# A change to a kernel

A Trainium2 kernel in raw Bass. Each change is traced through the code before it is run; then its result is given, and at the end why.

## The kernel

This version passes the check below.

~~~python
from contextlib import ExitStack
import concourse.bass as bass
from concourse import mybir
F32 = mybir.dt.float32
F32R = mybir.dt.float32r
ALU = mybir.AluOpType
ACT = mybir.ActivationFunctionType
AX = mybir.AxisListType
P = 128
BANK = 512
LN_EPS = 1e-5
RMS_EPS = 1e-6
class Signal:
    def __init__(self, sem, step=1):
        self.sem, self.step, self.count = sem, step, 0
    def next(self):
        self.count += self.step
        return (self, self.count)
class Lane:
    def __init__(self):
        self.items = []
    def do(self, emit, after=(), done=None):
        value = done.next() if done is not None else None
        self.items.append((emit, tuple(after), value))
        return value
    def hold(self, sig, value):
        self.items.append((None, ((sig, value),), None))
    def issue(self, eng):
        passed = {}
        for emit, after, value in self.items:
            for sig, need in after:
                if passed.get(id(sig), 0) < need:
                    eng.wait_ge(sig.sem, need)
                    passed[id(sig)] = need
            if emit is None:
                continue
            ins = emit(eng)
            if value is not None:
                ins.then_inc(value[0].sem, value[0].step)
        self.items = []
def interleave(*lists):
    live = [[g, n, 0] for g, n in lists if g is not None]
    while live:
        live.sort(key=lambda x: x[2] / x[1])
        g = live[0]
        g[2] += 1
        try:
            next(g[0])
        except StopIteration:
            live.pop(0)
def macaron(nc, a, out):
    x_dram = a["L0_attn_hidden_states"]
    B, S, D = x_dram.shape
    NT = S // P
    KC = D // P
    L = a["L0_ffn_Wdown"].shape[1]
    E = a["L0_ffn_We"].shape[0]
    H, HD = 16, D // 16
    G = 8
    GD = D // G
    T8 = P // HD
    NR = 32
    CR = NR // 2
    HQ = P // GD
    NHG = G // HQ
    assert S == BANK and KC == 2 and 2 * L == P and T8 == 8 and HD == 16 and HQ == 4
    ctx = ExitStack()
    with ctx:
        def sem(name, step=1):
            return Signal(ctx.enter_context(nc.semaphore(name)), step)
        def sbt(scope, name, shape, dt=F32):
            return scope.enter_context(nc.sbuf_tensor(name, shape, dt))
        PE, DVE, SCA, POOL, SP = Lane(), Lane(), Lane(), Lane(), Lane()
        s_pe, s_dve, s_act, s_pool = sem("s_pe"), sem("s_dve"), sem("s_act"), sem("s_pool")
        s_x = [sem(f"s_x{b}", 16) for b in range(B)]
        s_w = [sem(f"s_w{n}", 16) for n in range(30)]
        s_out = sem("s_out", 16)
        def pe(emit, after=()):
            return PE.do(emit, after, s_pe)
        def dve(emit, after=()):
            return DVE.do(emit, after, s_dve)
        def act(emit, after=()):
            return SCA.do(emit, after, s_act)
        def pool(emit, after=()):
            return POOL.do(emit, after, s_pool)
        psum = ctx.enter_context(nc.psum_tensor("psum", [P, 8, BANK], F32))
        bank_read = [[] for _ in range(8)]
        X = sbt(ctx, "X", [P, B, NT, D])
        ident = sbt(ctx, "ident", [P, P])
        mask8 = sbt(ctx, "mask8", [P, T8])
        half_neg = sbt(ctx, "half_neg", [P, 8])
        row1 = sbt(ctx, "row1", [2, 1])
        ones2f = sbt(ctx, "ones2f", [2, P])
        ones2 = sbt(ctx, "ones2", [2, P], F32R)
        wq = sbt(ctx, "wq", [P, 2, KC, D], F32R)
        wo = sbt(ctx, "wo", [P, 2, KC, D], F32R)
        wd = sbt(ctx, "wd", [P, 2, KC, 2 * L], F32R)
        wu = sbt(ctx, "wu", [P, 2, 2 * D], F32R)
        wg = sbt(ctx, "wg", [P, 2, KC, E], F32R)
        NB = D + 2 * D + D + E + D
        BQ, BU, BO, BG, BV = 0, D, 3 * D, 4 * D, 4 * D + E
        bias = sbt(ctx, "bias", [2, NB], F32R)
        gam = sbt(ctx, "gam", [P, 2, KC])
        bdn = sbt(ctx, "bdn", [P, 1])
        abq = sbt(ctx, "abq", [P, 2, KC])
        with ExitStack() as scope:
            n_w = [0]
            def load(dst, src, columns=False):
                s = s_w[n_w[0]]
                n_w[0] += 1
                return SP.do(lambda e: e.dma_start(dst, src, allow_slow_non_contiguous=columns), (), s)
            for b in range(2):
                SP.do(lambda e, b=b: e.dma_start(X[:, b, :, :], x_dram[b].rearrange("(p i) d -> p i d", i=NT)), (), s_x[b])
            raw_q = sbt(scope, "raw_q", [P, KC, D])
            raw_o = sbt(scope, "raw_o", [P, KC, D])
            raw_d = sbt(scope, "raw_d", [P, KC, 2, L])
            raw_u = sbt(scope, "raw_u", [P, 2 * D])
            raw_g = sbt(scope, "raw_g", [P, KC, E])
            raw_b = sbt(scope, "raw_b", [2, NB])
            bhi = sbt(scope, "bhi", [2, NB], F32R)
            t_q = load(raw_q[:, :, :], a["L0_ffn_Wq"].rearrange("(k c) n -> c k n", c=P))
            t_d = [load(raw_d[:, :, r, :], a["L0_ffn_Wdown"].rearrange("(k c) n -> c k n", c=P)) for r in range(2)]
            t_u = [load(raw_u[r * L:(r + 1) * L, :], a["L0_ffn_Wup"]) for r in range(2)]
            t_b = []
            for at, name in ((BQ, "L0_ffn_bq"), (BU, "L0_ffn_bup"), (BO, "L0_ffn_bo"), (BG, "L0_ffn_bg"), (BV, "L0_attn_bv")):
                src = a[name]
                for r in range(2):
                    t_b.append(load(raw_b[r:r + 1, at:at + src.shape[0]], src.rearrange("(o n) -> o n", o=1)))
            t_gam = [load(gam[:, n, :], a[name].rearrange("(k c) -> c k", c=P), True)
                     for n, name in enumerate(("L0_ffn_gamma1", "L0_ffn_gamma2"))]
            t_abq = [load(abq[:, n, :], a[name].rearrange("(k c) -> c k", c=P), True)
                     for n, name in enumerate(("L0_attn_bq", "L0_attn_bk"))]
            t_bdn = [load(bdn[r * L:(r + 1) * L, :], a["L0_ffn_bdown"].rearrange("(n o) -> n o", o=1)) for r in range(2)]
            t_o = load(raw_o[:, :, :], a["L0_ffn_Wo"].rearrange("(k c) n -> c k n", c=P))
            t_g = load(raw_g[:, :, :], a["L0_ffn_Wg"].rearrange("(k c) n -> c k n", c=P))
            for b in range(2, B):
                SP.do(lambda e, b=b: e.dma_start(X[:, b, :, :], x_dram[b].rearrange("(p i) d -> p i d", i=NT)), (), s_x[b])
            SCA.do(lambda e: e.preload_act_table_set("natural_log_exp_and_others"))
            t = pool(lambda e: e.memset(ident[:, :], 0.0))
            t_id = pool(lambda e: e.affine_select(out=ident[:, :], in_=ident[:, :], compare_op=ALU.not_equal, fill=1.0,
                                                  base=0, pattern=[[-1, P]], channel_multiplier=1), [t])
            pool(lambda e: e.memset(half_neg[:, :], -0.5))
            t_1 = pool(lambda e: e.memset(ones2f[:, :], 1.0))
            dve(lambda e: e.tensor_reduce(mask8[:, :], ident[:, :].rearrange("p (t c) -> p t c", t=T8), AX.X, ALU.add), [t_id])
            t_r = dve(lambda e: e.tensor_copy(row1[:, :], ident[0:2, 1:2]), [t_id])
            dve(lambda e: e.tensor_copy(ones2[:, :], ones2f[:, :]), [t_1])
            def split(dst_hi, dst_lo, src, landed):
                th = act(lambda e: e.activation(dst_hi, src, ACT.Copy), landed)
                dve(lambda e: e.tensor_tensor(dst_lo, src, dst_hi.bitcast(F32), ALU.subtract), [th, *landed])
            split(wq[:, 0], wq[:, 1], raw_q[:, :, :], [t_q])
            split(wd[:, 0], wd[:, 1], raw_d[:, :, :, :].rearrange("p k r l -> p k (r l)"), t_d)
            split(wu[:, 0], wu[:, 1], raw_u[:, :], t_u)
            t = act(lambda e: e.activation(bhi[:, :], raw_b[:, :], ACT.Copy), t_b)
            t = dve(lambda e: e.tensor_scalar(bhi[:, :], bhi[:, :].bitcast(F32), row1[:, 0:1], None, ALU.mult), [t, t_r])
            dve(lambda e: e.tensor_tensor(bias[:, :], raw_b[:, :], bhi[:, :].bitcast(F32), ALU.subtract), [t])
            split(wo[:, 0], wo[:, 1], raw_o[:, :, :], [t_o])
            split(wg[:, 0], wg[:, 1], raw_g[:, :, :], [t_g])
            for sig, value in (*t_gam, *t_abq, *t_bdn):
                SP.hold(sig, value)
            with nc.Block() as block:
                _issue(block, PE, DVE, SCA, POOL, SP)
        def stats(row, mv, rs, raw, width_rms):
            for i in range(NT):
                t = dve(lambda e, i=i: e.bn_stats(raw[:, i, :], X[:, row, i, :]), x_ready[row])
            for i in range(NT):
                t = dve(lambda e, i=i: e.bn_aggr(mv[:, i, :], raw[:, i, :]), [t])
            var = mv[:, :, 1]
            t = pool(lambda e: e.tensor_scalar(rs[:, 3, :], var, LN_EPS, None, ALU.add), [t])
            t = pool(lambda e: e.tensor_tensor(rs[:, 0, :], rs[:, 3, :], half_neg[:, 0:NT], ALU.pow), [t])
            if width_rms:
                t = pool(lambda e: e.tensor_tensor(rs[:, 3, :], var, rs[:, 0, :], ALU.mult), [t])
                t = pool(lambda e: e.tensor_tensor(rs[:, 3, :], rs[:, 3, :], rs[:, 0, :], ALU.mult), [t])
                t = pool(lambda e: e.tensor_scalar(rs[:, 3, :], rs[:, 3, :], RMS_EPS, None, ALU.add), [t])
                t = pool(lambda e: e.tensor_tensor(rs[:, 1, :], rs[:, 3, :], half_neg[:, 0:NT], ALU.pow), [t])
                t = pool(lambda e: e.tensor_tensor(rs[:, 2, :], rs[:, 1, :], rs[:, 0, :], ALU.mult), [t])
            return t
        def transposed_split(src, hl, bank, k, gamma, ready, hl_free):
            for i in range(NT):
                t = pe(lambda e, i=i: e.transpose(psum[:, bank, i * P:(i + 1) * P], src[:, i, k * P:(k + 1) * P], ident[:, :]),
                       [*ready, *bank_read[bank]])
            hi, lo, ps = hl[:, 0, k, :], hl[:, 1, k, :], psum[:, bank, :]
            th = act(lambda e: e.activation(hi, ps, ACT.Copy, scale=gamma), [t, *hl_free])
            tl = dve(lambda e: e.scalar_tensor_tensor(out=lo, in0=ps, scalar=gamma, in1=hi.bitcast(F32),
                                                      op0=ALU.mult, op1=ALU.subtract), [th])
            bank_read[bank] = [tl]
            return [th, tl], t
        def product(out_ap, terms, after, bias_at=None, width=0):
            if bias_at is not None:
                terms = [*terms, (ones2[:, :], bias[:, bias_at:bias_at + width])]
            for n, (l, r) in enumerate(terms):
                t = pe(lambda e, l=l, r=r, n=n: e.matmul(out_ap, l, r, start=(n == 0), stop=(n == len(terms) - 1)),
                       after if n == 0 else ())
            return t
        def three(hl, i, w):
            cols = slice(i * P, (i + 1) * P)
            return [(hl[:, x, k, cols], w[:, y, k]) for k in range(KC) for x, y in ((0, 0), (1, 0), (0, 1))]
        x_ready = [[(s_x[b], 16)] for b in range(B)]
        def ffn(tag):
            with ExitStack() as scope:
                def sb(name, shape, dt=F32):
                    return sbt(scope, f"{name}{tag}", shape, dt)
                raw = sb("bn_raw", [P, NT, 6])
                mv = [sb(f"mv{n}", [P, NT, 2]) for n in range(3)]
                rs = [sb(f"rs{n}", [P, 4, NT]) for n in range(3)]
                xs = sb("xs", [P, NT, D])
                hT = sb("hT", [P, 2, KC, S], F32R)
                la = sb("la", [P, S], F32R)
                qc = [sb(f"qc{n}", [P, NR * H + H]) for n in range(3)]
                kvc = [sb(f"kvc{n}", [P, NR, 2, HD]) for n in range(3)]
                kvx = [sb(f"kvx{n}", [P, CR, 2, T8, HD]) for n in range(2)]
                ex = [sb(f"ex{n}", [P, BANK]) for n in range(2)]
                mx = [sb(f"mx{n}", [P, NR]) for n in range(2)]
                sm = [sb(f"sm{n}", [P, NR]) for n in range(2)]
                rc = [sb(f"rc{n}", [P, NR]) for n in range(3)]
                at = [sb(f"at{n}", [P, CR * H + H]) for n in range(2)]
                on = [sb(f"on{n}", [P, BANK]) for n in range(2)]
                ot = [sb(f"ot{n}", [P, 2, D]) for n in range(2)]
                oT = sb("oT", [P, 2, KC, S], F32R)
                x1 = sb("x1", [P, NT, D])
                xs2 = sb("xs2", [P, NT, D])
                ssq = [sb(f"ssq{n}", [P, NT]) for n in range(2)]
                rms = [sb(f"rms{n}", [P, NT]) for n in range(2)]
                h2 = [sb(f"h2{n}", [P, 2, KC, S], F32R) for n in range(2)]
                gl = sb("gl", [P, NT, E])
                gs = sb("gs", [P, 3, NT])
                gate = [sb(f"gate{n}", [P, NT, E]) for n in range(2)]
                y = sb("y", [P, 4, D])
                we = sb("we", [P, 2, KC, E, D], F32R)
                s_we = [sem(f"s_we{tag}{k}", 16) for k in range(KC)]
                t_we = []
                for k in range(KC):
                    raw_e = kvx[1][:, k * CR // KC:(k + 1) * CR // KC].rearrange("p r w t d -> p (r w t d)").rearrange(
                        "p (e n) -> p e n", e=E)
                    t = SP.do(lambda e, k=k, raw_e=raw_e: e.dma_start(
                        raw_e, a["L0_ffn_We"][:, k * P:(k + 1) * P, :].rearrange("e c n -> c e n")), (), s_we[k])
                    th = act(lambda e, k=k, raw_e=raw_e: e.activation(we[:, 0, k], raw_e, ACT.Copy), [t])
                    t_we.append(dve(lambda e, k=k, raw_e=raw_e: e.tensor_tensor(
                        we[:, 1, k], raw_e, we[:, 0, k].bitcast(F32), ALU.subtract), [th]))
                for q in qc:
                    t_pad = pool(lambda e, q=q: e.memset(q[:, NR * H:], 0.0))
                for q in at:
                    t_pad = pool(lambda e, q=q: e.memset(q[:, CR * H:], 0.0))
                free = {("kvx", 1): t_we}
                ready = {}
                singles = [5, 6, 7]
                turn = [0, 0]
                def single():
                    turn[0] += 1
                    return singles[turn[0] % 3]
                def front(s):
                    m, r = mv[s % 3], rs[s % 3]
                    t = stats(s, m, r, raw, True)
                    ready["rs", s] = t
                    yield
                    for i in range(NT):
                        tx = dve(lambda e, i=i: e.tensor_scalar(xs[:, i, :], X[:, s, i, :], m[:, i, 0:1], r[:, 2, i:i + 1],
                                                                ALU.subtract, ALU.mult), [t, *free.get("xs", [])])
                    yield
                    hs = []
                    for k in range(KC):
                        tt, tp = transposed_split(xs, hT, single(), k, gam[:, 0, k:k + 1], [tx], free.get("hT", []))
                        hs += tt
                        free["xs"] = [tp]
                        yield
                    b = single()
                    terms = [(wd[:, y_, k, :], hT[:, x_, k, :]) for k in range(KC) for x_, y_ in ((0, 0), (1, 0), (0, 1))]
                    t = product(psum[:, b, :], terms, [*hs, *bank_read[b]])
                    yield
                    tm = act(lambda e: e.activation(la[:, :], psum[:, b, :], ACT.Identity, bias=bdn[:, 0:1]), [t, *free.get("la", [])])
                    up = slice(L, 2 * L)
                    tl = dve(lambda e: e.scalar_tensor_tensor(out=la[up, :], in0=psum[up, b, :], scalar=bdn[up, 0:1],
                                                              in1=la[up, :].bitcast(F32), op0=ALU.add, op1=ALU.subtract), [tm])
                    bank_read[b] = [tl]
                    for p in range(NT // 2):
                        n = (2 * s + p) % 3
                        bq = single()
                        for i in (2 * p, 2 * p + 1):
                            t = product(psum[:, bq, (i % 2) * D:(i % 2 + 1) * D], three(hT, i, wq), [*hs, *bank_read[bq]], BQ, D)
                        src = psum[:, bq, :].rearrange("p (b h d) -> p h b d", b=2, h=H)
                        dst = qc[n][:, 0:NR * H].rearrange("p (r h) -> p h r", h=H)
                        tq = dve(lambda e, src=src, dst=dst: e.transpose(dst, src), [t, *free.get(("qc", n), [])])
                        bank_read[bq] = [tq]
                        yield
                        for i in (2 * p, 2 * p + 1):
                            terms = [(la[:, i * P:(i + 1) * P], wu[:, y_, :]) for y_ in (0, 1)]
                            bk = 3 + i % 2
                            t = product(psum[:, bk, :], terms, [tl, *bank_read[3], *bank_read[4]], BU, 2 * D)
                        kv = psum[:, 3:5, :].rearrange("p b (g w d) -> p w b g d", w=2, d=HD)
                        src_k = kv[:, 0].rearrange("p b g d -> p g b d")
                        src_v = kv[:, 1].rearrange("p b g d -> p d b g")
                        fr = [t, *free.get(("kvc", n), [])]
                        dst = kvc[n][:, :, 0, :].rearrange("p r h -> p h r")
                        dve(lambda e, s_=src_k, dst=dst: e.transpose(dst, s_), fr)
                        dst = kvc[n][:, :, 1, :].rearrange("p r h -> p h r")
                        tk = dve(lambda e, s_=src_v, dst=dst: e.transpose(dst, s_), fr)
                        bank_read[3] = bank_read[4] = [tk]
                        ready["qkv", 2 * s + p] = [tq, tk]
                        yield
                    free["hT"] = free["la"] = [t]
                def expand(c):
                    pr, half = c // 2, c % 2
                    src = kvc[pr % 3][:, half * CR:(half + 1) * CR, :, :].rearrange("p r w d -> p (r w) d")
                    dst = kvx[c % 2][:, :, :, :, :].rearrange("p r w t d -> p (r w) t d")
                    fr = [*ready["qkv", pr], *free.get(("kvx", c % 2), [])]
                    toks = {}
                    for t8 in range(T8):
                        o, m = dst[:, :, t8, :], mask8[:, t8:t8 + 1]
                        who = EXPAND[t8]
                        if who == "V":
                            toks[who] = dve(lambda e, o=o, m=m: e.tensor_scalar(o, src, m, None, ALU.mult), fr)
                        elif who == "A":
                            toks[who] = act(lambda e, o=o, m=m: e.activation(o, src, ACT.Copy, scale=m), fr)
                        else:
                            toks[who] = pool(lambda e, o=o, m=m: e.tensor_scalar(o, src, m, 1.0, ALU.mult, ALU.mult), fr)
                    free["kvc", pr % 3] = [*free.get(("kvc", pr % 3), []), *toks.values()] if half else list(toks.values())
                    ready["kvx", c] = list(toks.values())
                def scores(c):
                    pr, half = c // 2, c % 2
                    b = single()
                    q, kx = qc[pr % 3], kvx[c % 2]
                    for r in range(CR):
                        j, a4 = r % 4, r // 4
                        at0 = (half * CR + r) * H
                        t = pe(lambda e, r=r, j=j, a4=a4, at0=at0: e.matmul(
                            psum[32 * j:32 * j + 32, b, a4 * P:(a4 + 1) * P], q[:, at0:at0 + 32], kx[:, r, 0, :, :],
                            start=True, stop=True), [*ready["kvx", c], *bank_read[b], t_pad])
                    free["qc", pr % 3] = [t]
                    e_, m_, s_, r_ = ex[c % 2], mx[c % 2], sm[c % 2], rc[c % 3]
                    ps = psum[:, b, :].rearrange("p (t g) -> p t g", g=H)
                    ev = e_[:, :].rearrange("p (t g) -> p t g", g=H)
                    t = dve(lambda e: e.tensor_reduce(m_[:, :], ps, AX.X, ALU.max), [t])
                    t = dve(lambda e: e.tensor_tensor(ev, ps, m_[:, :].unsqueeze(2).to_broadcast([P, NR, H]), ALU.subtract),
                            [t, *free.get(("ex", c % 2), [])])
                    bank_read[b] = [t]
                    t = act(lambda e: e.activation(e_[:, :], e_[:, :], ACT.Exp, scale=float(HD) ** -0.5), [t])
                    ready["ex", c] = [t]
                    t = dve(lambda e: e.tensor_reduce(s_[:, :], ev, AX.X, ALU.add), [t])
                    t = dve(lambda e: e.reciprocal(r_[:, :], s_[:, :]), [t])
                    ready["rc", c] = [t]
                def turn_probs(c):
                    b = single()
                    for a4 in range(4):
                        t = pe(lambda e, a4=a4: e.transpose(psum[:, b, a4 * P:(a4 + 1) * P], ex[c % 2][:, a4 * P:(a4 + 1) * P],
                                                            ident[:, :]), [*ready["ex", c], *bank_read[b]])
                    free["ex", c % 2] = [t]
                    src = psum[:, b, :].rearrange("p (r h) -> p r h", h=32)[:, :, 0:H]
                    dst = at[c % 2][:, 0:CR * H].rearrange("p (r h) -> p r h", h=H)
                    t = act(lambda e: e.activation(dst, src, ACT.Copy), [t, *free.get(("at", c % 2), [])])
                    bank_read[b] = [t]
                    ready["at", c] = [t]
                def attend(c):
                    b = single()
                    for r in range(CR):
                        j, a4 = r % 4, r // 4
                        t = pe(lambda e, r=r, j=j, a4=a4: e.matmul(
                            psum[32 * j:32 * j + 32, b, a4 * P:(a4 + 1) * P], at[c % 2][:, r * H:r * H + 32],
                            kvx[c % 2][:, r, 1, :, :], start=True, stop=True), [*ready["at", c], *bank_read[b], t_pad])
                    free["at", c % 2] = free["kvx", c % 2] = [t]
                    ps = psum[:, b, :].rearrange("p (t d) -> p t d", d=HD)
                    ov = on[c % 2][:, :].rearrange("p (t d) -> p t d", d=HD)
                    t = dve(lambda e: e.tensor_tensor(ov, ps, rc[c % 3][:, :].unsqueeze(2).to_broadcast([P, NR, HD]), ALU.mult),
                            [t, *ready["rc", c], *free.get(("on", c % 2), [])])
                    bank_read[b] = [t]
                    ready["on", c] = [t]
                def turn_out(pr):
                    for half in range(2):
                        for a4 in range(4):
                            t = pe(lambda e, a4=a4, half=half: e.transpose(
                                psum[:, 3 + half, a4 * P:(a4 + 1) * P], on[half][:, a4 * P:(a4 + 1) * P], ident[:, :]),
                                [*ready["on", 2 * pr + half], *bank_read[3], *bank_read[4]])
                        free["on", half] = [t]
                    src = psum[:, 3:5, :].rearrange("p w (r h) -> p h (w r)", h=32)[:, 0:H, :]
                    dst = ot[pr % 2][:, :, :].rearrange("p b (h d) -> p h b d", h=H)
                    t = dve(lambda e: e.transpose(dst, src), [t, *free.get(("ot", pr % 2), [])])
                    bank_read[3] = bank_read[4] = [t]
                    ready["ot", pr] = [t]
                def tokens_attend(s):
                    c0 = 4 * s
                    for c in range(c0, c0 + 4):
                        expand(c)
                        yield
                        scores(c)
                        yield
                        turn_probs(c)
                        yield
                        attend(c)
                        yield
                        if c % 2:
                            turn_out(c // 2)
                        yield
                def back(s):
                    m, r = mv[s % 3], rs[s % 3]
                    hs = []
                    for k in range(KC):
                        b = single()
                        for i in range(NT):
                            pr = 2 * s + i // 2
                            t = pe(lambda e, i=i, pr=pr, k=k, b=b: e.transpose(
                                psum[:, b, i * P:(i + 1) * P], ot[pr % 2][:, i % 2, k * P:(k + 1) * P], ident[:, :]),
                                [*ready["ot", pr], *bank_read[b]])
                        hi, lo = oT[:, 0, k, :], oT[:, 1, k, :]
                        th = act(lambda e, hi=hi, b=b: e.activation(hi, psum[:, b, :], ACT.Copy), [t, *free.get("oT", [])])
                        tl = dve(lambda e, hi=hi, lo=lo, b=b: e.tensor_tensor(lo, psum[:, b, :], hi.bitcast(F32), ALU.subtract), [th])
                        bank_read[b] = [tl]
                        hs += [th, tl]
                    free["ot", 0] = free["ot", 1] = [t]
                    for i in range(NT):
                        tx = dve(lambda e, i=i: e.tensor_scalar(x1[:, i, :], X[:, s, i, :], m[:, i, 0:1], r[:, 0, i:i + 1],
                                                                ALU.subtract, ALU.mult), [ready["rs", s], *free.get("x1", [])])
                    yield
                    for p in range(NT // 2):
                        b = single()
                        for i in (2 * p, 2 * p + 1):
                            t = product(psum[:, b, (i % 2) * D:(i % 2 + 1) * D], three(oT, i, wo), [*hs, *bank_read[b]], BO, D)
                        v = x1[:, 2 * p:2 * p + 2, :].rearrange("p i d -> p (i d)")
                        t = dve(lambda e, v=v, b=b: e.tensor_tensor(v, psum[:, b, :], v, ALU.add), [t, tx])
                        bank_read[b] = [t]
                        for i in (2 * p, 2 * p + 1):
                            tq = act(lambda e, i=i: e.activation(xs2[:, i, :], x1[:, i, :], ACT.Square,
                                                                 accum_out=ssq[s % 2][:, i:i + 1]), [t, *free.get("xs2", [])])
                        yield
                    free["oT"] = [(s_pe, s_pe.count)]
                    q = rms[s % 2]
                    tp = pool(lambda e: e.tensor_scalar(q[:, :], ssq[s % 2][:, :], 1.0 / D, RMS_EPS, ALU.mult, ALU.add), [tq])
                    tp = pool(lambda e: e.tensor_tensor(q[:, :], q[:, :], half_neg[:, 0:NT], ALU.pow), [tp])
                    xv = X[:, s].rearrange("p i d -> p (i d)")
                    t = dve(lambda e: e.scalar_tensor_tensor(out=xv, in0=x1[:, :, :].rearrange("p i d -> p (i d)"), scalar=0.5,
                                                             in1=xv, op0=ALU.mult, op1=ALU.add), [t])
                    ready["x", s] = t
                    yield
                    for i in range(NT):
                        ta = act(lambda e, i=i: e.activation(xs2[:, i, :], x1[:, i, :], ACT.Copy, scale=q[:, i:i + 1]), [tp])
                    free["x1"] = [t, ta]
                    yield
                    hs = []
                    for k in range(KC):
                        tt, tp_ = transposed_split(xs2, h2[s % 2], single(), k, gam[:, 1, k:k + 1], [ta], free.get(("h2", s % 2), []))
                        hs += tt
                        free["xs2"] = [tp_]
                        yield
                    ready["h2", s] = hs
                    b = single()
                    for i in range(NT):
                        t = product(psum[:, b, i * E:(i + 1) * E], three(h2[s % 2], i, wg), [*hs, *bank_read[b]], BG, E)
                    pg = psum[:, b, 0:NT * E].rearrange("p (i e) -> p i e", e=E)
                    g = gate[s % 2]
                    wide = lambda n: gs[:, n, :].unsqueeze(2).to_broadcast([P, NT, E])
                    t = dve(lambda e: e.tensor_reduce(gs[:, 0, :], pg, AX.X, ALU.max), [t])
                    t = dve(lambda e: e.tensor_tensor(gl[:, :, :], pg, wide(0), ALU.subtract), [t])
                    bank_read[b] = [t]
                    yield
                    t = act(lambda e: e.activation(gl[:, :, :], gl[:, :, :], ACT.Exp), [t])
                    t = dve(lambda e: e.tensor_reduce(gs[:, 1, :], gl[:, :, :], AX.X, ALU.add), [t])
                    t = dve(lambda e: e.reciprocal(gs[:, 2, :], gs[:, 1, :]), [t])
                    t = dve(lambda e: e.tensor_scalar(gs[:, 0, :], gs[:, 2, :], 0.5, None, ALU.mult), [t])
                    t = dve(lambda e: e.tensor_tensor(g[:, :, :], gl[:, :, :], wide(0), ALU.mult), [t, *free.get(("gate", s % 2), [])])
                    ready["gate", s] = t
                    yield
                def experts(s):
                    g, h = gate[s % 2], h2[s % 2]
                    done = []
                    for i in range(NT):
                        xi = X[:, s, i, :]
                        tv, ty = ready["x", s], []
                        for n, ep in enumerate((0, 1, 2, 3)):
                            b = turn[1] % 3
                            turn[1] += 1
                            t = product(psum[:, b, :], [(l, w) for l, w in three(h, i, we[:, :, :, 2 * ep:2 * ep + 2, :])],
                                        [*t_we, *ready["h2", s], *bank_read[b]])
                            for u in range(2):
                                e_ = 2 * ep + u
                                ps, gc = psum[:, b, u * D:(u + 1) * D], g[:, i, e_:e_ + 1]
                                if ep % 2 == 0:
                                    tr = tv = dve(lambda e, ps=ps, gc=gc, xi=xi: e.scalar_tensor_tensor(
                                        out=xi, in0=ps, scalar=gc, in1=xi, op0=ALU.mult, op1=ALU.add), [t, tv, ready["gate", s]])
                                else:
                                    slot = ep // 2 * 2 + u
                                    tr = act(lambda e, ps=ps, gc=gc, slot=slot: e.activation(y[:, slot, :], ps, ACT.Copy, scale=gc),
                                             [t, ready["gate", s], *free.get("y", [])])
                                    ty = [tr]
                            bank_read[b] = [tr]
                            yield
                        ta = pool(lambda e: e.tensor_tensor(y[:, 0:2, :], y[:, 0:2, :], y[:, 2:4, :], ALU.add), ty)
                        ta = pool(lambda e: e.tensor_tensor(y[:, 0, :], y[:, 0, :], y[:, 1, :], ALU.add), [ta])
                        ta = pool(lambda e, xi=xi: e.tensor_tensor(xi, xi, y[:, 0, :], ALU.add), [ta, tv])
                        free["y"] = [ta]
                        done.append(ta)
                    free["h2", s % 2] = [t]
                    free["gate", s % 2] = [tv, tr]
                    x_ready[s] = [done[-1]]
                for step in range(B + 3):
                    interleave(
                        (experts(step - 3), 4 * NT) if 0 <= step - 3 else (None, 1),
                        (back(step - 2), 10) if 0 <= step - 2 < B else (None, 1),
                        (tokens_attend(step - 1), 20) if 0 <= step - 1 < B else (None, 1),
                        (front(step), 9) if step < B else (None, 1),
                    )
                    if tag == "b" and 0 <= step - 3 < B:
                        b = step - 3
                        SP.do(lambda e, b=b: e.dma_start(out[b].rearrange("(p i) d -> p i d", i=NT), X[:, b, :, :]),
                              x_ready[b], s_out)
                if tag == "b":
                    SP.hold(s_out, 16 * B)
                with nc.Block() as block:
                    _issue(block, PE, DVE, SCA, POOL, SP)
        def attention():
            NQ = S // 2
            HH = G // 2
            with ExitStack() as scope:
                def sb(name, shape, dt=F32):
                    return sbt(scope, f"{name}_s", shape, dt)
                aw = [sb(f"aw{n}", [P, 2, KC, D], F32R) for n in range(3)]
                neg_id = sb("neg_id", [P, P], F32R)
                raw = sb("bn_raw", [P, NT, 6])
                mv = sb("mv", [P, NT, 2])
                rs = sb("rs", [P, 4, NT])
                xs = sb("xs", [P, NT, D])
                hT = sb("hT", [P, 2, KC, S], F32R)
                parts = [sb(f"part{n}", [P, 2, S], F32R) for n in range(2)]
                qs = [sb(f"qs{n}", [3 * GD, G, S], F32R) for n in range(2)]
                ks = [sb(f"ks{n}", [3 * GD, G, S], F32R) for n in range(2)]
                v = [sb(f"v{n}", [P, NT, D]) for n in range(2)]
                tree = sb("tree", [P, HH, NQ])
                mr = [sb(f"mr{n}", [P, NQ], F32R) for n in range(2)]
                ex = [sb(f"ex{n}", [P, G, NQ]) for n in range(3)]
                rec = [sb(f"rec{n}", [P, NQ]) for n in range(2)]
                ct = sb("ct", [P, NHG, NQ])
                s_aw = [sem(f"s_aw{n}", 16) for n in range(3)]
                s_st = [sem(f"s_st{n}", 16) for n in range(12)]
                aw_raw = ex[0][:, 0:6, :].rearrange("p (n k) d -> p n k d", n=3)
                for n, name in enumerate(("Wq", "Wk", "Wv")):
                    t = SP.do(lambda e, n=n, name=name: e.dma_start(
                        aw_raw[:, n], a[f"L0_attn_{name}"].rearrange("(k c) n -> c k n", c=P)), (), s_aw[n])
                    th = act(lambda e, n=n: e.activation(aw[n][:, 0], aw_raw[:, n], ACT.Copy), [t])
                    t_aw = dve(lambda e, n=n: e.tensor_tensor(aw[n][:, 1], aw_raw[:, n], aw[n][:, 0].bitcast(F32), ALU.subtract), [th])
                t_neg = dve(lambda e: e.tensor_scalar(neg_id[:, :], ident[:, :], -1.0, None, ALU.mult))
                free, ready = {("ex", 0): [t_aw]}, {}
                def front(b):
                    t = stats(b, mv, rs, raw, False)
                    yield
                    for i in range(NT):
                        tx = dve(lambda e, i=i: e.tensor_scalar(xs[:, i, :], X[:, b, i, :], mv[:, i, 0:1], rs[:, 0, i:i + 1],
                                                                ALU.subtract, ALU.mult), [t, *free.get("xs", [])])
                    yield
                    hs = []
                    for k in range(KC):
                        tt, tp = transposed_split(xs, hT, 7, k, 1.0, [tx], free.get("hT", []))
                        hs += tt
                        free["xs"] = [tp]
                        yield
                    stacked = []
                    slot = 0
                    for w, dst in ((1, ks[b % 2]), (0, qs[b % 2])):
                        for hg in range(NHG):
                            terms = [(aw[w][:, y_, k, hg * P:(hg + 1) * P], hT[:, x_, k, :])
                                     for k in range(KC) for x_, y_ in ((0, 0), (1, 0), (0, 1))]
                            t = product(psum[:, 7, :], terms, [t_aw, *hs, *bank_read[7]])
                            yield
                            n = slot % 2
                            hi, lo, bc = parts[n][:, 0, :], parts[n][:, 1, :], abq[:, w, hg:hg + 1]
                            th = act(lambda e, hi=hi, bc=bc: e.activation(hi, psum[:, 7, :], ACT.Identity, bias=bc),
                                     [t, *free.get(("part", n), [])])
                            tl = dve(lambda e, hi=hi, lo=lo, bc=bc: e.scalar_tensor_tensor(
                                out=lo, in0=psum[:, 7, :], scalar=bc, in1=hi.bitcast(F32), op0=ALU.add, op1=ALU.subtract), [th])
                            bank_read[7] = [tl]
                            toks = []
                            for row, x_ in enumerate((0, 0, 1) if w == 0 else (0, 1, 0)):
                                for h in range(HQ):
                                    tt = SP.do(lambda e, row=row, x_=x_, h=h, n=n, dst=dst, hg=hg: e.dma_start(
                                        dst[row * GD:(row + 1) * GD, hg * HQ + h, :].bitcast(F32),
                                        parts[n][h * GD:(h + 1) * GD, x_, :].bitcast(F32)),
                                        [th, tl, *free.get(("stack", b % 2), [])], s_st[slot * 3 + row])
                                toks.append(tt)
                            free["part", n] = toks
                            stacked += toks
                            slot += 1
                            yield
                    for p in range(NT // 2):
                        for i in (2 * p, 2 * p + 1):
                            t = product(psum[:, 7, (i % 2) * D:(i % 2 + 1) * D], three(hT, i, aw[2]), [*hs, *bank_read[7]], BV, D)
                        t = act(lambda e, p=p: e.activation(
                            v[b % 2][:, 2 * p:2 * p + 2, :].rearrange("p i d -> p (i d)"), psum[:, 7, :], ACT.Copy),
                            [t, *free.get(("v", b % 2), [])])
                        bank_read[7] = [t]
                        yield
                    free["hT"] = [(s_pe, s_pe.count)]
                    ready["v", b] = t
                    ready["stack", b] = stacked
                def of(u):
                    return u // (2 * NT), u // NT % 2, u % NT
                def half_banks(u, half):
                    return 2 * ((2 * u + half) % 3)
                def score(u, half):
                    b, nq, m = of(u)
                    b0 = half_banks(u, half)
                    for g in range(HH):
                        h = half * HH + g
                        dst = psum[:, b0 + g // 2, (g % 2) * NQ:(g % 2 + 1) * NQ]
                        t = pe(lambda e, h=h, dst=dst: e.matmul(dst, ks[b % 2][:, h, m * P:(m + 1) * P],
                                                                qs[b % 2][:, h, nq * NQ:(nq + 1) * NQ],
                                                                start=(h % 2 == 0), stop=False, skip_group_check=True),
                               [*ready["stack", b], *bank_read[b0], *bank_read[b0 + 1]])
                    ready["score", u, half] = t
                    if half and nq == 1 and m == NT - 1:
                        free["stack", b % 2] = [t]
                def heads(u, half):
                    b0 = half_banks(u, half)
                    return psum[:, b0:b0 + 2, :].rearrange("p k (g n) -> p (k g) n", g=2)
                def maximum(u):
                    t0 = act(lambda e: e.activation(tree[:, :, :], heads(u, 0), ACT.Copy), [ready["score", u, 0], *free.get("tree", [])])
                    t = dve(lambda e: e.tensor_tensor(tree[:, :, :], heads(u, 1), tree[:, :, :], ALU.max), [t0, ready["score", u, 1]])
                    t = dve(lambda e: e.tensor_tensor(tree[:, 0:2, :], tree[:, 0:2, :], tree[:, 2:4, :], ALU.max), [t])
                    t = dve(lambda e: e.tensor_tensor(mr[u % 2][:, :], tree[:, 0, :], tree[:, 1, :], ALU.max),
                            [t, *free.get(("mr", u % 2), [])])
                    free["tree"] = [t]
                    ready["max", u] = t
                def shift(u):
                    toks = []
                    for half in range(2):
                        b0 = half_banks(u, half)
                        for g in range(HH):
                            dst = psum[:, b0 + g // 2, (g % 2) * NQ:(g % 2 + 1) * NQ]
                            t = pe(lambda e, dst=dst: e.matmul(dst, neg_id[:, :], mr[u % 2][:, :], start=False, stop=True,
                                                               skip_group_check=True), [ready["max", u], t_neg])
                        te = act(lambda e, half=half: e.activation(ex[u % 3][:, half * HH:(half + 1) * HH, :], heads(u, half), ACT.Exp,
                                                                   scale=float(D) ** -0.5), [t, *free.get(("ex", u % 3), [])])
                        bank_read[b0] = bank_read[b0 + 1] = [te]
                        toks.append(te)
                    free["mr", u % 2] = [t]
                    ready["ex", u] = toks
                def total(u):
                    e_ = ex[u % 3]
                    t = dve(lambda e: e.tensor_tensor(tree[:, :, :], e_[:, 0:4, :], e_[:, 4:8, :], ALU.add),
                            [*ready["ex", u], *free.get("tree", [])])
                    t = dve(lambda e: e.tensor_tensor(tree[:, 0:2, :], tree[:, 0:2, :], tree[:, 2:4, :], ALU.add), [t])
                    r = rec[u % 2]
                    t = dve(lambda e: e.tensor_tensor(r[:, :], tree[:, 0, :], tree[:, 1, :], ALU.add), [t, *free.get(("rec", u % 2), [])])
                    free["tree"] = [t]
                    ready["total", u] = t
                def inverse(u):
                    r = rec[u % 2]
                    t = act(lambda e: e.activation(r[:, :], r[:, :], ACT.Ln), [ready["total", u]])
                    t = act(lambda e: e.activation(r[:, :], r[:, :], ACT.Exp, scale=-1.0), [t])
                    ready["inverse", u] = t
                def normalise(u):
                    e_, r = ex[u % 3], rec[u % 2]
                    by = lambda n: r[:, :].unsqueeze(1).to_broadcast([P, n, NQ])
                    tp = pool(lambda e: e.tensor_tensor(e_[:, 0:MG, :], e_[:, 0:MG, :], by(MG), ALU.mult), [ready["inverse", u]])
                    tv = dve(lambda e: e.tensor_tensor(e_[:, MG:G, :], e_[:, MG:G, :], by(G - MG), ALU.mult), [ready["inverse", u]])
                    free["rec", u % 2] = [tp, tv]
                    ready["probs", u] = [tp, tv]
                def values(u):
                    b, nq, m = of(u)
                    for hg in range(NHG):
                        for j in range(HQ):
                            h = hg * HQ + j
                            t = pe(lambda e, h=h, j=j, hg=hg: e.matmul(
                                psum[32 * j:32 * j + 32, 6, hg * NQ:(hg + 1) * NQ], v[b % 2][:, m, h * GD:(h + 1) * GD],
                                ex[u % 3][:, h, :], start=(m == 0 and hg == 0), stop=(m == NT - 1), skip_group_check=True),
                                [ready["v", b], *ready["probs", u], *(bank_read[6] if m == 0 else ())])
                    free["ex", u % 3] = [t]
                    if m < NT - 1:
                        return
                    if nq == 1:
                        free["v", b % 2] = [t]
                    tc = act(lambda e: e.activation(ct[:, :, :].rearrange("p g n -> p (g n)"), psum[:, 6, :], ACT.Copy),
                             [t, *free.get("ct", [])])
                    bank_read[6] = [tc]
                    ready["ct"] = tc
                def finish(u):
                    b, nq, m = of(u)
                    if m < NT - 1:
                        return
                    ni = NQ // P
                    for i in range(ni):
                        for hg in range(NHG):
                            t = pe(lambda e, i=i, hg=hg: e.transpose(psum[:, 7, (i * NHG + hg) * P:(i * NHG + hg + 1) * P],
                                                                     ct[:, hg, i * P:(i + 1) * P], ident[:, :]),
                                   [ready["ct"], *bank_read[7]])
                    free["ct"] = [t]
                    xv = X[:, b, nq * ni:(nq + 1) * ni, :].rearrange("p i d -> p (i d)")
                    t = dve(lambda e: e.tensor_tensor(xv, psum[:, 7, :], xv, ALU.add), [t])
                    bank_read[7] = [t]
                    x_ready[b] = [t]
                units = 2 * NT * B
                for _ in front(0):
                    pass
                ahead = None
                for u in range(units + 3):
                    if u < units and of(u)[1:] == (0, 0):
                        for _ in ahead or ():
                            pass
                        ahead = front(of(u)[0] + 1) if of(u)[0] + 1 < B else None
                    if u < units:
                        score(u, 0)
                    if 0 <= u - 1 < units:
                        shift(u - 1)
                    if 0 <= u - 2 < units:
                        inverse(u - 2)
                        normalise(u - 2)
                    if u < units:
                        score(u, 1)
                        maximum(u)
                    if 0 <= u - 1 < units:
                        total(u - 1)
                    if 0 <= u - 3 < units:
                        values(u - 3)
                        finish(u - 3)
                    for _ in range(2):
                        if ahead is not None:
                            next(ahead, None)
                with nc.Block() as block:
                    _issue(block, PE, DVE, SCA, POOL, SP)
        ffn("a")
        attention()
        ffn("b")
MG = 6
EXPAND = "VPVAVPVA"
def _issue(block, pe_lane, dve_lane, act_lane, pool_lane, sp_lane):
    @block.tensor
    def _(e):
        pe_lane.issue(e)
    @block.vector
    def _(e):
        dve_lane.issue(e)
    @block.scalar
    def _(e):
        act_lane.issue(e)
    @block.gpsimd
    def _(e):
        pool_lane.issue(e)
    @block.sync
    def _(e):
        sp_lane.issue(e)
_INS = ["L0_attn_hidden_states", "L0_attn_Wq", "L0_attn_bq", "L0_attn_Wk", "L0_attn_bk", "L0_attn_Wv", "L0_attn_bv",
        "L0_ffn_gamma1", "L0_ffn_Wq", "L0_ffn_bq", "L0_ffn_Wdown", "L0_ffn_bdown", "L0_ffn_Wup", "L0_ffn_bup",
        "L0_ffn_Wo", "L0_ffn_bo", "L0_ffn_gamma2", "L0_ffn_Wg", "L0_ffn_bg", "L0_ffn_We"]
def kernel(**inputs):
    import numpy as _np
    import concourse.bacc as _bacc
    from concourse.bass_utils import run_bass_kernel_spmd as _run
    nc = _bacc.Bacc("TRN2", target_bir_lowering=False, num_devices=1)
    arrays, aps = {}, {}
    for name in _INS:
        v = _np.ascontiguousarray(inputs[name])
        arrays[f"in_{name}"] = v
        aps[name] = nc.dram_tensor(f"in_{name}", v.shape, mybir.dt.from_np(v.dtype), kind="ExternalInput").ap()
    shape = arrays["in_L0_attn_hidden_states"].shape
    out = nc.dram_tensor("out", shape, F32, kind="ExternalOutput").ap()
    macaron(nc, aps, out)
    r = _run(nc, [arrays], core_ids=[0])
    return r.results[0]["out"]
~~~

## The check

Each version is built for the chip and then run in the instruction-level simulator with its race detector on. The run must end, and the outputs must be finite and agree with the reference within bounds. A version can fail by a data race, a semaphore race, a deadlock, NaN or inf, wrong values, a read of memory that it has not written, or a refusal by the build. The simulator fills memory that was never written with NaN and refuses most reads of bytes that still belong to an earlier tile. The race detector takes semaphore waits and drains, with what follows from them, as order. Queue order serves between TensorE's matmuls and transposes, except in the row-tile case below; on another engine it does not order a compute instruction's write after an earlier compute instruction's read, whatever the distance. It also counts as data races, when nothing orders them, two engines on one PSUM bank and 32-partition quadrant, reads included; two matmuls from different row tiles of one tiling mode into one bank and quadrant; and two Pool instructions in which different Q7 cores both read or both write the same 16 partitions, the cores being counted from each operand's start partition. A wait on an engine's compute instruction covers its earlier compute instructions. Most reads of SBUF or PSUM bytes last written under another tensor's name are refused, padding included.

## Change 1, to the kernel above

~~~diff
--- before.py
+++ after.py
@@ -226,6 +226,7 @@
                 gate = [sb(f"gate{n}", [P, NT, E]) for n in range(2)]
                 y = sb("y", [P, 4, D])
                 we = sb("we", [P, 2, KC, E, D], F32R)
+                negm = [sb(f"negm{n}", [P, 2, NT]) for n in range(3)]
                 s_we = [sem(f"s_we{tag}{k}", 16) for k in range(KC)]
                 t_we = []
                 for k in range(KC):
@@ -249,12 +250,16 @@
                     return singles[turn[0] % 3]
                 def front(s):
                     m, r = mv[s % 3], rs[s % 3]
+                    nm = negm[s % 3]
                     t = stats(s, m, r, raw, True)
+                    for n, of in ((0, 2), (1, 0)):
+                        t = pool(lambda e, n=n, of=of: e.tensor_tensor(nm[:, n, :], m[:, :, 0], r[:, of, :], ALU.mult), [t])
+                        t = pool(lambda e, n=n: e.tensor_scalar(nm[:, n, :], nm[:, n, :], -1.0, 0.0, ALU.mult, ALU.add), [t])
                     ready["rs", s] = t
                     yield
                     for i in range(NT):
-                        tx = dve(lambda e, i=i: e.tensor_scalar(xs[:, i, :], X[:, s, i, :], m[:, i, 0:1], r[:, 2, i:i + 1],
-                                                                ALU.subtract, ALU.mult), [t, *free.get("xs", [])])
+                        tx = pool(lambda e, i=i: e.tensor_scalar(xs[:, i, :], X[:, s, i, :], r[:, 2, i:i + 1], nm[:, 0, i:i + 1],
+                                                                 ALU.mult, ALU.add), [t, *free.get("xs", [])])
                     yield
                     hs = []
                     for k in range(KC):
@@ -265,12 +270,12 @@
                     b = single()
                     terms = [(wd[:, y_, k, :], hT[:, x_, k, :]) for k in range(KC) for x_, y_ in ((0, 0), (1, 0), (0, 1))]
                     t = product(psum[:, b, :], terms, [*hs, *bank_read[b]])
-                    yield
                     tm = act(lambda e: e.activation(la[:, :], psum[:, b, :], ACT.Identity, bias=bdn[:, 0:1]), [t, *free.get("la", [])])
                     up = slice(L, 2 * L)
                     tl = dve(lambda e: e.scalar_tensor_tensor(out=la[up, :], in0=psum[up, b, :], scalar=bdn[up, 0:1],
                                                               in1=la[up, :].bitcast(F32), op0=ALU.add, op1=ALU.subtract), [tm])
                     bank_read[b] = [tl]
+                    yield
                     for p in range(NT // 2):
                         n = (2 * s + p) % 3
                         bq = single()
@@ -375,21 +380,27 @@
                     bank_read[3] = bank_read[4] = [t]
                     ready["ot", pr] = [t]
                 def tokens_attend(s):
-                    c0 = 4 * s
-                    for c in range(c0, c0 + 4):
-                        expand(c)
-                        yield
-                        scores(c)
-                        yield
-                        turn_probs(c)
-                        yield
-                        attend(c)
-                        yield
-                        if c % 2:
-                            turn_out(c // 2)
+                    for c in range(4 * s, 4 * s + 4 if s < B else 4 * s + 1):
+                        if c == 0:
+                            expand(0)
+                        if c < 4 * B:
+                            scores(c)
+                            yield
+                        if c:
+                            turn_probs(c - 1)
+                            yield
+                            attend(c - 1)
+                        yield
+                        if c + 1 < 4 * B:
+                            expand(c + 1)
+                        yield
+                        if c and c % 2 == 0:
+                            turn_out(c // 2 - 1)
                         yield
                 def back(s):
-                    m, r = mv[s % 3], rs[s % 3]
+                    r, nm = rs[s % 3], negm[s % 3]
+                    while ("ot", 2 * s + 1) not in ready:
+                        yield
                     hs = []
                     for k in range(KC):
                         b = single()
@@ -405,8 +416,8 @@
                         hs += [th, tl]
                     free["ot", 0] = free["ot", 1] = [t]
                     for i in range(NT):
-                        tx = dve(lambda e, i=i: e.tensor_scalar(x1[:, i, :], X[:, s, i, :], m[:, i, 0:1], r[:, 0, i:i + 1],
-                                                                ALU.subtract, ALU.mult), [ready["rs", s], *free.get("x1", [])])
+                        tx = pool(lambda e, i=i: e.tensor_scalar(x1[:, i, :], X[:, s, i, :], r[:, 0, i:i + 1], nm[:, 1, i:i + 1],
+                                                                 ALU.mult, ALU.add), [ready["rs", s], *free.get("x1", [])])
                     yield
                     for p in range(NT // 2):
                         b = single()
@@ -492,7 +503,7 @@
                     interleave(
                         (experts(step - 3), 4 * NT) if 0 <= step - 3 else (None, 1),
                         (back(step - 2), 10) if 0 <= step - 2 < B else (None, 1),
-                        (tokens_attend(step - 1), 20) if 0 <= step - 1 < B else (None, 1),
+                        (tokens_attend(step - 1), 20) if 0 <= step - 1 <= B else (None, 1),
                         (front(step), 9) if step < B else (None, 1),
                     )
                     if tag == "b" and 0 <= step - 3 < B:
~~~

### Trace

1. Hunks in order.
 - `negm`: three new SBUF tensors [P, 2, NT].
 - `front`: four Pool ops fill `nm`. The `xs` normalise moves from DVE to Pool with operands `r[:, 2, i]` and `nm[:, 0, i]`.
 - `front`: a `yield` moves from before the `la` evacuation to after it (one `single()` bank, `la`, `bank_read[b]`).
 - `tokens_attend`: skewed by one unit. It touches `qc`, `kvc`, `kvx`, `ex`, `rc`, `at`, `on`, `ot` and banks 3 to 7.
 - `back`: a spin until `("ot", 2*s+1)` exists. The `x1` normalise moves to Pool with `nm[:, 1, i]`.
 - The step loop admits `tokens_attend(B)`.

2. Space and legality. `negm` adds 3 x 32 = 96 bytes per partition. B is not printed, so no total can be formed, and the growth is small. The new Pool operands are all SBUF fp32 (`X`, `xs`, `x1`, `m`, `r`, `nm`), so the ban on Pool touching PSUM is not met. The two [P,1] scalars share one dtype. Every operand starts at partition 0 and covers 128, so each Q7 core stays on its own 16 partitions.

3. Values. `nm[:, 0]` = -(mean * r2) and `nm[:, 1]` = -(mean * r0). Then X*r2 + nm0 equals (X - mean)*r2, and x1 uses r0 with nm1. The pairs `(0, 2), (1, 0)` match the uses. `r[:, 2]` is the last thing `stats(..., True)` writes, and its token is the first `[t]`. Each of the four ops waits on its predecessor's s_pool value, which also meets the Trainium skill's warning (GPSIMD Engine Reference) that consecutive Pool instructions are no barrier.

4. Reuse of `negm[s % 3]` and `rs[s % 3]`: is the Pool write at front(s) ordered after the Pool reads in back(s-3)? Those reads are emitted at step s-1. In stats, the second Pool op (writes rs 0) waits on the first one's s_pool value, which covers every earlier Pool instruction. The rs 2 and nm writes wait later still. The first op writes only rs 3, which nothing outside stats reads. Ordered.

5. `mv[s % 3]`: DVE `bn_aggr` rewrites what Pool read in front(s-3). In back(s-3) the DVE add takes `[t, tx]`, and tx is now a Pool value after those reads. DVE passes that wait at step s-1, before this `bn_aggr`.
 `raw`: DVE no longer waits directly on the Pool statistics before the next `bn_stats`. The DVE op in `transposed_split` waits th, which follows the PE transpose, the Pool xs, the Pool stats and the last `bn_aggr`. That chain orders the next front.

6. `xs`: Pool writes wait `free["xs"]`, the last PE transpose. `x1`: Pool writes wait `free["x1"] = [t, ta]`, the DVE update of X and the last ACT read; the Square reads are earlier on ACT and covered by ta. X: the Pool reads of `X[:, s]` precede DVE's write, since that DVE op waits the add, which waited tx. The X data reaches Pool through `x_ready`, `bn_stats`, `bn_aggr` and the Pool chain.

7. Moved yield. The bank is now taken, read, and recorded as `bank_read[b] = [tl]` before any other generator can call `single()`. This narrows exposure. All other `single()` users also record before yielding, so rotation over 5, 6, 7 is safe in any interleaving.

8. Does `expand(c + 1)` find its `ready["qkv", pr]`? The critical one is c = 4s+3, needing pr = 2s+2 from front(s+1) in the same step. Front's calls: stats 1, xs 2, k 3 and 4, la 5, qc 6, kv and ready 7, then 8 and 9.
 Tokens s=0: c=0 takes calls 1-4, c=1 5-9, c=2 10-14, c=3 15-19, with expand(4) in call 18. That call runs only when 17/20 = 0.85 is minimal, so front has at least 8 calls (7/9 = 0.78). The key exists.
 Tokens s>=1: five calls each, expand(4s+4) in call 19 at 0.90, so front has 9 calls. Exists. At s = B-1, `c + 1 < 4 * B` stops it.

9. `qc` and `kvc`, three slots. At step s, front's p=0 reuses the slot of pr 2s-3, finished in the previous step. p=1 reuses that of pr 2s-2: qc is rewritten in call 8, when tokens have at least 16 calls. scores(4s-3) came in call 6 (5 for the first s) and expand(4s-3) in call 4 (3 for the first s). So `free["qc", n]` and both halves of `free["kvc", n]` hold the right tokens.

10. `kvx`, two slots. Iteration c emits scores(c), turn_probs(c-1), attend(c-1), then expand(c+1) into slot (c-1)%2. `free["kvx", (c-1)%2]` was just set by attend(c-1). expand(1) at c=0 waits `t_we`, the readers of the borrowed bytes. scores(c) reads only the other slot.

11. `ex`: scores(c) overwrites what turn_probs(c-2) read, and that was emitted in iteration c-1. The DVE sum's read is covered because `reciprocal` waits on it. `at`: turn_probs(c-1) waits attend(c-3).
 `rc[c % 3]`: attend(c-3) read it in iteration c-2. Within scores(c), the DVE subtract waits on the preceding DVE reduce, covering it. `sm`: reciprocal(c-2) was waited by attend(c-2) in iteration c-1. `on`: turn_out(c//2 - 1) at even c follows attend(c-1) and precedes attend(c) in iteration c+1. Middle trip c=6: turn_out(2) reads on from 4 and 5, correct.

12. `ot`, two slots, the tightest place. turn_out(2s+1) lands in iteration 4s+4, call 5 of tokens_attend(s+1), in the same step as back(s). The `while` spin holds back until the key is present. turn_out(2s+2) rewrites ot[0] in call 15, at progress 0.70. Could it precede back's transposes? After tokens call 5 (progress 0.25) back has made only two or three of its calls, so its next one performs the transposes and sets `free["ot", 0]`, well below 0.70. Safe.

13. Tail: tokens_attend(B) has only c = 4B: turn_probs(4B-1), attend, turn_out(2B-1). It runs at step B+1, beside back(B-1), whose spin ends at that fourth call. The gate `<= B` admits it, so the spin is finite.

14. Deadlock: every wait names a token of an item already emitted, so the lanes' queue orders and the waits are all consistent with one emission order. No cycle arises from moving work to Pool. Each engine increments only its own semaphore, so no semaphore race is added.

15. Banks 3 and 4: front's kv block and turn_out each write, read and record with no yield between. The new interleaving therefore still meets `bank_read[3]` and `bank_read[4]` in emission order.

16. Weighing: no fault was found. The riskiest new access is turn_out(2s+2) writing ot[0] while back(s) starts late; it is closed by `free["ot", 0] = free["ot", 1] = [t]` being emitted before call 15. What remains is an unprinted builder rule on Pool's two pointer scalars. The forecast is a pass.

Verdict before the run: it passes the check (chance of passing: 88 in 100).

### Result

The version passed the check.

## Why change 1 passed

A near version failed with a data race:

~~~text
PsumBankConflict: PSUM bank conflict (core 0): PE WRITE(psum) and the earlier Activation READ(psum) both use PSUM bank 5, partitions 0-31, and nothing orders them: the earlier instruction is Activation instruction #25 and engine PE is only synchronized with Activation instructions through #24.
Prior Instruction I-4813 : ACT Activation out=[dt.float32r@laa_set:[[512, 128], [1, 512]]] in=[dt.float32@psum_set+2560:[[4096, 128], [1, 512]], dt.float32@bdn_set:[[1, 128], [1, 1]], 1, 0] func=ActivationFunctionType.Identity  update:S[s_act]++1
[cut]
~~~

From that version to this one:

~~~diff
--- before.py
+++ after.py
@@ -271,5 +271,4 @@
                     terms = [(wd[:, y_, k, :], hT[:, x_, k, :]) for k in range(KC) for x_, y_ in ((0, 0), (1, 0), (0, 1))]
                     t = product(psum[:, b, :], terms, [*hs, *bank_read[b]])
-                    yield
                     tm = act(lambda e: e.activation(la[:, :], psum[:, b, :], ACT.Identity, bias=bdn[:, 0:1]), [t, *free.get("la", [])])
                     up = slice(L, 2 * L)
@@ -277,4 +276,5 @@
                                                               in1=la[up, :].bitcast(F32), op0=ALU.add, op1=ALU.subtract), [tm])
                     bank_read[b] = [tl]
+                    yield
                     for p in range(NT // 2):
                         n = (2 * s + p) % 3
~~~

The weak place is the bank `front` takes for its down-projection. A bank is safe only if its reader is recorded in `bank_read[b]` before the third later `single()` call brings the rotation of three back to it. The passing version emits the Identity activation, the DVE op and `bank_read[b] = [tl]`, and only then yields.

The near version yields right after `product`. A hand count of its step 1 puts three token calls in that gap: `scores(2)`, `turn_probs(1)` and `attend(1)`. Each calls `single()`, so `attend(1)` gets bank 5 again with a stale `bank_read[5]`.

The message fits: the read at `psum_set+2560` is bank 5 and feeds `la` with `bdn`. By count it is activation #25. `attend(1)` waits only for `turn_probs(1)`, activation #24. The writing matmul is not named, so `attend(1)` is likely.

The old kernel had the same early yield. Its token schedule put `turn_out(0)`, `expand(2)` and `scores(2)` in that gap at step 1, and of these only `scores(2)` calls `single()`, so the schedule protected it. The skewed `tokens_attend` removed that protection.

The deciding rule comes from the check and the message: two engines on one PSUM bank and quadrant must be ordered. The Trainium skill's PSUM page calls such an overlap a hardware error.

The trace in hindsight. The forecast was right. Step 7 decided it: the bank is "taken, read, and recorded" before another generator can call `single()`. It did not work out that the old yield would collide under the new skew, and step 16 ranked the `ot` reuse as riskier, though step 12 closes that. Recounted: `expand(4)` in call 18 at 0.85, `expand(4s+4)` in call 19 at 0.90, the tail's `turn_out` in its fourth call, and `negm` at 96 bytes all hold. The pass settles step 16's doubt about a builder rule on Pool's two pointer scalars, for this build and simulator. The chip itself was not run.

To carry over. When generators share a rotating PSUM bank and their schedule is changed, check that every user emits its readers and records them in the bank's free list before it yields. Otherwise count the bank requests that can fall in the gap.
